# A change to a kernel

A Trainium2 kernel in raw Bass. Each change is traced through the code before it is run; then its result is given, and at the end why.

## The inputs

The reference program's inputs, by name, type and shape:

~~~text
L0_attn_x: float32 [16, 256, 128]
L0_attn_ln_g: float32 [128]
L0_attn_ln_b: float32 [128]
L0_attn_w_qkv: float32 [1024, 128]
L0_attn_w_out: float32 [128, 512]
L0_ffn_router_w: float32 [128, 8]
L0_ffn_router_b: float32 [8]
L0_ffn_sw1: float32 [128, 256]
L0_ffn_sb1: float32 [256]
L0_ffn_sw2: float32 [256, 128]
L0_ffn_sb2: float32 [128]
L0_ffn_rw1: float32 [8, 128, 256]
L0_ffn_rb1: float32 [8, 256]
L0_ffn_rw2: float32 [8, 256, 128]
L0_ffn_rb2: float32 [8, 128]
L1_attn_ln_w: float32 [128]
L1_attn_ln_b: float32 [128]
L1_attn_uv_w: float32 [640, 128]
L1_attn_uv_b: float32 [640]
L1_attn_gamma: float32 [2, 128]
L1_attn_beta: float32 [2, 128]
L1_attn_w: float32 [127]
L1_attn_o_w: float32 [128, 256]
L1_attn_o_b: float32 [128]
L1_ffn_gate_w: float32 [32, 128]
L1_ffn_gate_bias: float32 [32]
L1_ffn_expert_gate: float32 [32, 64, 128]
L1_ffn_expert_up: float32 [32, 64, 128]
L1_ffn_expert_down: float32 [32, 128, 64]
L1_ffn_shared_gate: float32 [128, 128]
L1_ffn_shared_up: float32 [128, 128]
L1_ffn_shared_down: float32 [128, 128]
~~~

## The kernel

This version passes the check below. Parts that the changes do not touch are left out, as marked.

~~~python
from contextlib import ExitStack
import numpy as np
import concourse.bass as bass
from concourse import mybir
F32 = mybir.dt.float32
F32R = mybir.dt.float32r
BF16 = mybir.dt.bfloat16
ALU = mybir.AluOpType
ACT = mybir.ActivationFunctionType
AX_X = mybir.AxisListType.X
P = 128
SEQS, SEQ, D = 16, 256, 128
# ... lines 13 to 15 left out
STEPS = SEQS // G
LAST = STEPS - 1
# ... lines 18 to 54 left out
        self.engine, self.met = engine, {}
# ... lines 56 to 59 left out
def two_layers(nc, A, out):
    pe, act, dve, pool, sp = nc.tensor, nc.scalar, nc.vector, nc.gpsimd, nc.sync
    with ExitStack() as ctx:
# ... lines 63 to 78 left out
        for name, whole in (("wqk", wqk_whole), ("wv", wv_whole), ("uvw", uvw_whole)):
# ... lines 80 to 181 left out
        scratch1 = nc.dram_tensor("scratch1", (E1, TOK), F32).ap()
# ... lines 183 to 197 left out
        def columns1(s):
            return yc[1 if s == LAST else 0]
# ... lines 200 to 211 left out
            "y0_turned", "z0_turned", "y1_turned", "z1_turned"))
        Y0_HIGH, Y0_LOW, Y1_COLS, Y1_HIGH, Y1_LOW = (event(n) for n in (
            "y0_high", "y0_low", "y1_cols", "y1_high", "y1_low"))
        Z0_HIGH, Z0_COLS, Z0_LOW, Z1_HIGH, Z1_COLS, Z1_LOW = (event(n) for n in (
            "z0_high", "z0_cols", "z0_low", "z1_high", "z1_cols", "z1_low"))
        WQK_SPLIT, WV_SPLIT, UVW_SPLIT = event("wqk_split"), event("wv_split"), event("uvw_split")
        PROJECTED, SWAPPED, STRAIGHT, TURNED_K, TURNED_Q, ROPED_K, ROPED = (event(n, PAIRS) for n in (
            "projected", "swapped", "straight", "turned_k", "turned_q", "roped_k", "roped"))
        VALUES, VALUE_ROWS = event("values", TILES), event("value_rows", TILES)
        SCORES, MAXIMA, INVERTED, WEIGHED, OUT_COLS = (event(n, UNITS) for n in (
            "scores", "maxima", "inverted", "weighed", "out_cols"))
        EXPS, TRANSPOSED, PT = (event(n, 2 * UNITS) for n in ("exps", "transposed", "pt"))
        DEN_TURNED, DEN_COPIED, NORMALISED = event("den_turned"), event("den_copied"), event("normalised", PAIRS)
        LOGITS0, LOGITS0_ROWS, LOGITS0_LESS, EXP0, WEIGHTS0, WEIGHTS0_TURNED, WT0 = (event(n) for n in (
            "logits0", "logits0_rows", "logits0_less", "exp0", "weights0", "weights0_turned", "wt0"))
        UP0, GELU, DOWN0 = (event(n, 2 * (E0 + 1)) for n in ("up0", "gelu", "down0"))
        WEIGHTED0, ADDED0 = event("weighted0", E0), event("added0", E0 - 2)
        ATTENTION_OUT, JOINED0 = event("attention_out"), event("joined0")
        LAY0, ROWS0, X1, X1S = event("lay0"), event("rows0"), event("x1"), event("x1s")
        LOGITS1, TANH1, WEIGHTS1, WEIGHTS1_TURNED, WT1 = (
            event(n) for n in ("logits1", "tanh1", "weights1", "weights1_turned", "wt1"))
        UV, UV_SILU, AFFINE, SWAPPED1, TURNED1, ROPED1 = (event(n, k) for n, k in (
            ("uv", 3), ("uv_silu", 3), ("affine", 2), ("swapped1", 2), ("turned1", 2), ("roped1", 2)))
        V1, V1_BIASED, V1_SILU, QK1, KERNEL1, KV1, GATED = (event(n, 2) for n in (
            "v1", "v1_biased", "v1_silu", "qk1", "kernel1", "kv1", "gated"))
        GATE, SILU, UP, HH_WEIGHED, DOWN = (event(n, CH1 + 1) for n in (
            "gate", "silu", "up", "hh_weighed", "down"))
        HH_POOL, HH_DVE = event("hh_pool", CH1 - 2), event("hh_dve", 2)
        GATED_OUT, LAY1, ROWS1, OUT_ROWS = event("gated_out"), event("lay1"), event("rows1"), event("out_rows")
        HIGH, LOW = event("high"), event("low", 13)
        DVE_OWN, POOL_OWN = Chain(semaphore("dve_own")), Chain(semaphore("pool_own"))
        def wb_layer0(k, s):
            return WB[k], 16 * (s + 1) + 64 * max(0, s - 1)
        def wb_layer1(n, s):
            return WB[n % RING], 16 * min(s + 2, STEPS) + 64 * s + 32 * (n // RING + 1)
        def hh_event(s, c):
            if c < 0:
                return HH_WEIGHED.at(s, 0)
            return HH_POOL.at(s, c) if c < CH1 - 2 else HH_DVE.at(s, c - (CH1 - 2))
        def spread(ap, dims):
            return bass.AP(tensor=ap.tensor, offset=ap.offset, ap=[list(ap.ap[0])] + [list(d) for d in dims])
        def seqs(ap):
            return ap.rearrange("p (g t) -> p g t", g=G)
        def table(rope, i):
            return spread(rope[:, i, :], [(0, G), (1, SEQ)])
        first_loads = ["cols", "wqk", "wv", "rope0", "rw0", "gw", "w1"]
        load_order = first_loads + [n for n in weights if n not in first_loads]
        def load(engine, name):
            t, src = weights[name]
            engine.dma_start(t[tuple(slice(None) for _ in t.shape)], src).then_inc(LOADED[name], 16)
        staged = [("sgu", 0)] + [(n, c) for n in ("eg", "eu") for c in range(0, CH1, 4)]
        SPLIT_RW0, SPLIT_W1, SPLIT_STAGED = 0, 1, 4
        def staging(n):
            name, c = staged[n]
            chunks = 2 if name == "sgu" else 4
            half = gu[:, n % 2, :].rearrange("p (c k) -> p c k", k=P)[:, 0:chunks, :]
            src = A["sgu"] if name == "sgu" else A[name][:, c:c + 4, :]
            parts = [sgu[:, part, :, :] if name == "sgu" else {"eg": eg, "eu": eu}[name][:, part, c:c + 4, :]
                     for part in range(2)]
            return half, src, parts
        def sp_program():
            w = Waits(sp)
            sp.dma_start(xin[:, 0, :, :], A["x"][0]).then_inc(*X[0].one)
            for n, name in enumerate(load_order):
                if n % 2 == 0:
                    load(sp, name)
            sp.dma_start(xin[:, 1, :, :], A["x"][1]).then_inc(*X[1].one)
            def stage(n):
                if n >= 2:
# ... lines 281 to 287 stand in the diff
                    w.wait_ge(*WT0.at(s))
                for k in range(RING):
                    w.wait_ge(*(wb_layer0(k, 0) if s == 1 else wb_layer1(RING + k, s - 2)) if s else (WB[k], 0))
                if s:
                    by_token = bass.AP(tensor=scratch0.tensor, offset=0, ap=[[1, P], [P, E0 * TILES]])
                    with nc.allow_non_contiguous_dma(reason="a weight of 4 bytes goes to each row"):
# ... lines 294 to 299 stand in the diff
                for k in range(RING):
                    if s == 1:
                        w.wait_ge(*WEIGHTED0.at(0, 2 * k + 1))
                    elif s:
                        w.wait_ge(*HH_WEIGHED.at(s - 2, 1 + 2 * (RING + k) + 1))
                    src = bass.AP(tensor=scratch0.tensor, offset=2 * k * TOK,
                                  ap=[[0, P], [TOK, 2], [1, TOK]])
                    sp.dma_start(wb[:, 2 * k:2 * k + 2, :], src).then_inc(WB[k], 16)
            def weights_layer1(s, n):
                k = n % RING
                if n == 0:
                    w.wait_ge(*WT1.at(s))
                    sp.dma_start(scratch1, wt1[:, :]).then_inc(*SCRATCH1.one)
                w.wait_ge(*SCRATCH1.at(s))
                if n >= RING:
                    w.wait_ge(*HH_WEIGHED.at(s, 1 + 2 * (n - RING) + 1))
                elif s < LAST:
                    w.wait_ge(*WEIGHTED0.at(s + 1, 2 * k + 1))
                else:
                    w.wait_ge(*HH_WEIGHED.at(s - 1, 1 + 2 * (RING + k) + 1))
                for par in range(2):
                    src = bass.AP(tensor=scratch1.tensor, offset=(4 * n + par) * TOK,
                                  ap=[[0, 64], [2 * TOK, 2], [1, TOK]])
                    sp.dma_start(wb[64 * par:64 * par + 64, 2 * k:2 * k + 2, :], src).then_inc(WB[k], 16)
            def denominators(s):
                w.wait_ge(*DEN_COPIED.at(s))
                w.wait_ge(*DEN_WIDE.at(s - 1))
                sp.dma_start(scratch2, wden).then_inc(*SCRATCH2.one)
                w.wait_ge(*SCRATCH2.at(s))
                if s == 1:
                    w.wait_ge(*Z1_TURNED.at(0))
                else:
                    w.wait_ge(*GATED.at(s - 1))
                w.wait_ge(*UVW_SPLIT.at(0))
                w.wait_ge(*HH_POOL.at(s - 2))
                w.wait_ge(*HH_DVE.at(s - 2))
                w.wait_ge(*OUT.at(s - 2))
                for par in range(2):
                    src = bass.AP(tensor=scratch2.tensor, offset=par * TOK,
                                  ap=[[0, 64], [2 * TOK, PAIRS], [1, TOK]])
                    sp.dma_start(wide[64 * par:64 * par + 64, :, :], src).then_inc(*DEN_WIDE.one)
            def output(s):
                w.wait_ge(*OUT_ROWS.at(s))
                sp.dma_start(out[s], orow[:, :, :]).then_inc(*OUT.one)
            for s in range(STEPS):
                if s == 0:
                    stage(0)
                    stage(1)
                    stage(2)
                    stage(3)
                    stage(4)
# ... lines 351 to 356 stand in the diff
                    stage(6)
                denominators(s)
                if s:
                    for n in range(RING):
                        weights_layer1(s - 1, n)
                if s + 2 < STEPS:
                    w.wait_ge(*X1.at(s))
                    sp.dma_start(xin[:, s % 2, :, :], A["x"][s + 2]).then_inc(*X[s % 2].one)
# ... lines 365 to 373 stand in the diff
            w = Waits(pe)
            freed = {}
            def take(k):
                if k in freed:
                    w.wait_ge(*freed[k])
            def turn_rows(src, k, done, emptied):
                take(k)
                for t in range(TILES):
                    m = pe.transpose(bank(k)[:, t * P:(t + 1) * P], src[:, t, :], ident[:, :])
                m.then_inc(*done.one)
                freed[k] = emptied
            def long_product(k, high, low, moving):
                pe.matmul(bank(k), high, moving[:, 0, :], start=True, stop=False)
                pe.matmul(bank(k), high, moving[:, 1, :], start=False, stop=False)
                return pe.matmul(bank(k), low, moving[:, 0, :], start=False, stop=True)
            def turn_y0(s, k):
                w.wait_ge(*Y0_ROWS.at(s))
                turn_rows(y0r, k, Y0_TURNED, Y0_LOW.at(s))
            def turn_z0(s, k):
                w.wait_ge(*Z0_ROWS.at(s))
                turn_rows(z0r, k, Z0_TURNED, Z0_LOW.at(s))
            def turn_y1(s, k):
                w.wait_ge(*Y1_ROWS.at(s))
                turn_rows(y1r, k, Y1_TURNED, Y1_COLS.at(s))
            def turn_z1(s, k):
                w.wait_ge(*Z1_ROWS.at(s))
                turn_rows(z1r, k, Z1_TURNED, Z1_LOW.at(s))
            def project(s, p, k):
                w.wait_ge(*WQK_SPLIT.at(0))
                w.wait_ge(*Z0_HIGH.at(s))
                take(k)
                for part in range(2):
                    pe.matmul(bank(k), wqk[:, part, p * P:(p + 1) * P], zc[:, 0, :], start=part == 0, stop=False)
                w.wait_ge(*Z0_LOW.at(s))
                pe.matmul(bank(k), wqk[:, 0, p * P:(p + 1) * P], zc[:, 1, :],
                          start=False, stop=True).then_inc(*PROJECTED.one)
                freed[k] = (ROPED if s else STRAIGHT).at(s, p)
            def values(s, t, k):
                w.wait_ge(*WV_SPLIT.at(0))
                take(k)
                for part in range(2):
                    pe.matmul(bank(k), zc[:, 0, t * P:(t + 1) * P], wv[:, part, :], start=part == 0, stop=False)
                pe.matmul(bank(k), zc[:, 1, t * P:(t + 1) * P], wv[:, 0, :],
                          start=False, stop=True).then_inc(*VALUES.one)
                freed[k] = VALUE_ROWS.at(s, t)
            def scores(s, u):
                p, g = u // G, u % G
                banks = [score_bank(u, par) for par in range(2)]
                for b in banks:
                    take(b)
                    pe.matmul(ps[:, b, P:3 * P], short_ident[:, :],
                              mask[:, :, :].rearrange("p q k -> p (q k)"), start=True, stop=False,
                              skip_group_check=True)
                w.wait_ge(*ROPED_K.at(s, p))
                w.wait_ge(*ROPED.at(s, p))
                for qt in range(2):
                    for par, b in enumerate(banks):
                        rows = slice(64 * par, 64 * par + 64)
                        q0 = g * SEQ + qt * P
                        m = pe.matmul(ps[:, b, qt * SEQ:(qt + 1) * SEQ], qr[rows, p, q0:q0 + P],
                                      kr[rows, p, g * SEQ:(g + 1) * SEQ], start=False, stop=True,
                                      skip_group_check=True)
                m.then_inc(*SCORES.one)
                for par, b in enumerate(banks):
                    freed[b] = EXPS.at(s, 2 * u + par)
            def turn(s, u, par):
                k = TURN_BANKS[par]
                w.wait_ge(*EXPS.at(s, 2 * u + par))
# ... lines 442 to 612 left out
            def attention(s):
                first, second = s == 0, s == 1
                if first:
# ... lines 616 to 618 left out
                for u in range(UNITS):
                    if u and (second or s > 1 and u > 2):
                        weigh(s, u - 1)
                    turn(s, u, 0)
                    if u and first or u == 2 and s > 1:
# ... lines 624 to 633 left out
                    if u == 0 and second:
                        rows0(0, score_bank(0, 1))
                    if u == 5 and first:
                        turn_weights0(s, score_bank(5, 1))
                    if u == 4 and second:
                        turn_z1(0, score_bank(4, 1))
                    if u == 5 and second:
                        uv(0, 2, 0, 3)
                    if u == 6 and second:
                        uv(0, 0, 1, 4)
                        v1(0, 0, 5)
                    if u == 6 and not second:
                        up0_half(s, E0, 0)
                    if u == 7 and not second:
                        up0_half(s, E0, 1)
                if second:
# ... lines 650 to 655 left out
                if second:
# ... lines 657 to 659 left out
            def experts0(s):
                x, n, more = s - 1, s + 1, s < LAST
# ... lines 662 to 740 left out
            def experts1(s):
                x, n, more = s - 1, s + 1, s < LAST
# ... lines 743 to 817 left out
            up1(LAST, -1)
            up1(LAST, 0)
            down1(LAST, -1)
            up1(LAST, 1)
            gated_out(LAST)
            up1(LAST, 2)
            for c in range(CH1):
                down1(LAST, c)
                if c + 3 < CH1:
                    up1(LAST, c + 3)
            rows1(LAST, 4)
        def act_program():
# ... lines 830 to 848 left out
            def y1_high(s):
                w.wait_ge(*Y1_COLS.at(s))
                if s < LAST:
# ... lines 852 to 885 left out
            def exp0(s):
                w.wait_ge(*LOGITS0_LESS.at(s))
                act.activation(pr0[:, :, :], lg0[:, :, :], ACT.Exp).then_inc(*EXP0.one)
# ... lines 889 to 901 left out
                act.activation(hid[:, n % 4, :], bank(UPS0[n % 2]), ACT.Gelu,
                               bias=cols[:, C_B1 + 2 * e + c:C_B1 + 2 * e + c + 1],
                               scale=1.0).then_inc(*GELU.one)
            def lay1(s):
                w.wait_ge(*DOWN.at(s))
                act.activation(lay[:, :], bank(ACC), ACT.Identity, bias=cols[:, C_OB:C_OB + 1],
                               scale=1.0).then_inc(*LAY1.one)
            def normalise(layer, twice, s, dst, src, done):
                w.wait_ge(*SHIFT[layer].at(s))
                for t in range(TILES):
                    m = act.activation(dst[:, t, :], src[:, t, :], ACT.Identity,
                                       bias=shift[:, layer, twice, t:t + 1],
                                       scale=rstd[:, layer, twice, t:t + 1])
                m.then_inc(*done.one)
            def y0_rows(s):
                if s > 1:
                    w.wait_ge(*ADDED0.at(s - 1))
                normalise(0, 0, s, y0r, xin[:, s % 2, :, :], Y0_ROWS)
            def z0_rows(s):
                w.wait_ge(*X1S.at(s - 2))
                normalise(0, 1, s, z0r, xin[:, s % 2, :, :], Z0_ROWS)
            def y1_rows(s):
                normalise(1, 0, s, y1r, x1, Y1_ROWS)
            def z1_rows(s):
                w.wait_ge(*NORMALISED.at(s))
                normalise(1, 1, s, z1r, x1, Z1_ROWS)
            def tanh1(s, k):
                w.wait_ge(*LOGITS1.at(s))
                act.activation(er1[:, :], bank(k)[:, 0:TILES * E1], ACT.Tanh, scale=0.5).then_inc(*TANH1.one)
            def wt1_copy(s, k):
                w.wait_ge(*WEIGHTS1_TURNED.at(s))
                w.wait_ge(*SCRATCH1.at(s - 1))
                copy(wt1[:, :], bank(k)[0:E1, :], WT1)
            def uv_silu(s, c, i, dst, k):
                w.wait_ge(*UV.at(s, i))
                if s == 0 and c == 2:
                    w.wait_ge(*LOW.at(0, SPLIT_STAGED + len(staged) - 1))
                elif s == 0:
                    w.wait_ge(*WEIGHED.at(1, 6 + c))
                act.activation(dst, bank(k), ACT.Silu, bias=cols[:, C_UVB + c:C_UVB + c + 1],
                               scale=1.0).then_inc(*UV_SILU.one)
            def affine1(s):
                w.wait_ge(*UV_SILU.at(s, 0))
                w.wait_ge(*QK1.at(s - 1))
                if s == 0:
                    w.wait_ge(*V1_BIASED.at(0))
                for i in range(2):
                    act.activation(affine(s, i), bs[:, :], ACT.Identity, bias=cols[:, C_BETA + i:C_BETA + i + 1],
                                   scale=cols[:, C_GAMMA + i:C_GAMMA + i + 1]).then_inc(*AFFINE.one)
            def v1_silu(s, h):
                w.wait_ge(*V1_BIASED.at(s, h))
                act.activation(vrow[h][:, :, :], vrow[h][:, :, :], ACT.Silu).then_inc(*V1_SILU.one)
            def silu(s, c):
                w.wait_ge(*GATE.at(s, c + 1))
                if c >= 2:
                    w.wait_ge(*hh_event(s, c - 3))
                else:
                    if s < LAST:
                        w.wait_ge(*NORMALISED.at(s + 1))
                    if s:
                        w.wait_ge(*hh_event(s - 1, (14, 15, 13)[c + 1]))
                act.activation(sgl[:, (c + 1) % 3, :], bank(UPS1[2 * ((c + 1) % 2)]), ACT.Silu).then_inc(*SILU.one)
            def attention(s):
                first, second = s == 0, s == 1
                if first or second:
                    exps(s, 0, 0)
                    exps(s, 0, 1)
                for u in range(1, UNITS):
# ... lines 970 to 976 stand in the diff
                    if u == 6 and first:
                        wt0_copy(s, score_bank(5, 1))
                    if u == 5 and second:
                        z1_cols(0, score_bank(4, 1))
                    exps(s, u, 1)
                    if u == 2 and s > 1:
                        out_cols(s, 0)
                    if u == 3 and second:
                        z1_rows(0)
                if second:
                    uv_silu(0, 2, 0, bs[:, :], 3)
                    out_cols(s, 6)
                    uv_silu(0, 0, 1, ut[0][0], 4)
                    v1_silu(0, 0)
                    out_cols(s, 7)
                    denominators(s, 6)
                    uv_silu(0, 1, 2, ut[0][1], 0)
                    v1_silu(0, 1)
                    gelu(s, E0)
                    gelu_half(s, 0, 0)
                else:
                    gelu_half(s, E0, 0)
                    out_cols(s, 6)
                    gelu_half(s, E0, 1)
                    gelu_half(s, 0, 0)
                    out_cols(s, 7)
                    denominators(s, 6)
                gelu_half(s, 0, 1)
                if second:
                    affine1(0)
            def experts0(s):
                x, n, more = s - 1, s + 1, s < LAST
                if more:
                    z0_rows(n)
                gelu(s, 1)
                if more:
                    z0_cols(n, 3)
                gelu(s, 2)
                gelu(s, 3)
                if s > 1:
                    wt1_copy(x, 6)
                gelu(s, 4)
                gelu(s, 5)
                if s == 0:
                    y0_rows(n)
                gelu(s, 6)
                if more:
                    value_rows(n, 0, 3)
                if s == 0:
                    y0_high(n, 6)
                gelu(s, 7)
                if more:
                    value_rows(n, 1, 6 if s else 3)
                    value_rows(n, 2, 3 if s else 2)
                if more:
                    value_rows(n, 3, 6 if s else 3)
            def experts0_and_chain1(s):
                x, n = s - 1, s + 1
                y1_rows(x)
                gelu(s, 1)
                y1_cols(x, 3)
                z0_rows(n)
                gelu(s, 2)
                y1_high(x)
                tanh1(x, 3)
                gelu(s, 3)
                z0_cols(n, 6)
                gelu(s, 4)
                gelu(s, 5)
                gelu(s, 6)
                value_rows(n, 0, 3)
                gelu(s, 7)
                value_rows(n, 1, 3)
                value_rows(n, 2, 3)
                value_rows(n, 3, 3)
                wt1_copy(x, 3)
            def experts1(s):
                x, n, more = s - 1, s + 1, s < LAST
                silu(x, -1)
                silu(x, 0)
                if more:
                    y0_rows(n)
                silu(x, 1)
                if more:
                    y0_high(n, 3)
                silu(x, 2)
                z1_rows(s)
                silu(x, 3)
                z1_cols(s, 6)
                silu(x, 4)
                y1_rows(s)
                silu(x, 5)
                uv_silu(s, 2, 0, bs[:, :], 3)
                affine1(s)
                y1_cols(s, 6)
                silu(x, 6)
                uv_silu(s, 0, 1, ut[s][0], 2)
                uv_silu(s, 1, 2, ut[s][1], 3)
                silu(x, 7)
                tanh1(s, 2)
                silu(x, 8)
                v1_silu(s, 0)
                silu(x, 9)
                v1_silu(s, 1)
                if not more:
                    y1_high(s)
                for c in range(10, 15):
                    silu(x, c)
                if not more:
                    wt1_copy(s, 6)
                silu(x, 15)
# ... lines 1088 to 1093 stand in the diff
            act.activation(short_ident[:, :], ident[:, :], ACT.Identity).then_inc(*SHORT_IDENT.one)
            z0_rows(0)
            y0_rows(0)
            z0_cols(0, 6)
            y0_high(0, 7)
            for t, k in enumerate((4, 5, 4, 5)):
                value_rows(0, t, k)
            for s in range(STEPS):
                attention(s)
                if s == 1:
                    experts0_and_chain1(s)
                else:
                    experts0(s)
                if s:
                    experts1(s)
            for c in range(-1, CH1):
                silu(LAST, c)
            lay1(LAST)
        def dve_program():
            w = Waits(dve)
            def own(instruction):
                instruction.then_inc(*DVE_OWN.one())
                w.wait_ge(*DVE_OWN.last())
            def variance(layer, src):
                for t in range(TILES):
                    m = dve.bn_stats(stats[:, layer, t, :], src[:, t, :])
                own(m)
                for t in range(TILES):
                    m = dve.bn_aggr(mv[:, layer, t, :], stats[:, layer, t, :])
                own(m)
                dve.tensor_scalar(ve[:, layer, 0, :], mv[:, layer, :, 1], EPS, None, ALU.add)
                dve.tensor_scalar(ve[:, layer, 1, :], mv[:, layer, :, 1], 1.0 + EPS, EPS * EPS,
                                  ALU.mult, ALU.add).then_inc(*VARIANCE[layer].one)
            def variance0(s):
                w.wait_ge(*X[s % 2].at(s // 2))
                variance(0, xin[:, s % 2, :, :])
            def variance1(s):
                w.wait_ge(*X1.at(s))
                variance(1, x1)
            def shifts(layer, s):
                w.wait_ge(*RSTD[layer].at(s))
                mean = mv[:, layer, :, 0]
                dve.scalar_tensor_tensor(
                    out=shift[:, layer, :, :], in0=spread(mean, [(0, 2), (2, TILES)]), scalar=-1.0,
                    in1=rstd[:, layer, :, :], op0=ALU.mult, op1=ALU.mult).then_inc(*SHIFT[layer].one)
            def y0_low(s, k):
                w.wait_ge(*Y0_HIGH.at(s))
                dve.tensor_tensor(columns0(s)[:, 1, :], bank(k), columns0(s)[:, 0, :].bitcast(F32),
                                  ALU.subtract).then_inc(*Y0_LOW.one)
            def z0_low(s, k):
                w.wait_ge(*Z0_COLS.at(s))
                dve.tensor_tensor(zc[:, 1, :], bank(k), zc[:, 0, :].bitcast(F32), ALU.subtract).then_inc(*Z0_LOW.one)
            def z1_low(s, k):
                w.wait_ge(*Z1_COLS.at(s))
                dve.tensor_tensor(zc[:, 1, :], bank(k), zc[:, 0, :].bitcast(F32), ALU.subtract).then_inc(*Z1_LOW.one)
            def split_wqk():
                w.wait_ge(LOADED["wqk"], 16)
                own(dve.tensor_copy(wqk[:, 0, :], wqk_whole))
                dve.tensor_tensor(wqk[:, 1, :], wqk_whole, wqk[:, 0, :].bitcast(F32),
                                  ALU.subtract).then_inc(*WQK_SPLIT.one)
            def y1_low(s):
                w.wait_ge(*Y1_HIGH.at(s))
                dve.tensor_tensor(columns1(s)[:, 1, :], y1f[s], columns1(s)[:, 0, :].bitcast(F32),
                                  ALU.subtract).then_inc(*Y1_LOW.one)
            def rope_in(s, p, k):
                h = p % 2
                w.wait_ge(LOADED["rope0"], 16)
                w.wait_ge(*PROJECTED.at(s, p))
                w.wait_ge(*(ROPED.at(s, p - 2) if p >= 2 else KV1.at(s - 2)))
# ... lines 1163 to 1176 left out
            def maxima(s, u):
                first, second = score_bank(u, 0), score_bank(u, 1)
                w.wait_ge(*SCORES.at(s, u))
                w.wait_ge(*(EXPS.at(s, 2 * (u - 3) + 1) if u >= 3 else EXPS.at(s - 1)))
                parts = [(first, 0, 2)] if second == first + 1 else [(first, 0, 1), (second, 1, 1)]
# ... lines 1182 to 1230 left out
            def route0_weights(s):
                w.wait_ge(*EXP0.at(s))
                w.wait_ge(*SCRATCH0.at(s - 1))
                own(dve.tensor_reduce(sm0[:, :], pr0[:, :, :], AX_X, ALU.add))
                own(dve.reciprocal(mx0[:, :], sm0[:, :]))
                own(dve.tensor_tensor(pr0[:, :, :], pr0[:, :, :], spread(mx0[:, :], [(1, TILES), (0, E0)]),
                                      ALU.mult))
                dve.scalar_tensor_tensor(
                    out=wr0[:, :, :].rearrange("p e t -> p t e"), in0=mr0[:, :, :], scalar=TAKEN, in1=pr0[:, :, :],
                    op0=ALU.is_equal, op1=ALU.mult).then_inc(*WEIGHTS0.one)
# ... lines 1241 to 1270 left out
            def out_rows(s, k):
# ... lines 1272 to 1274 left out
                w.wait_ge(*GATED.at(min(s + 1, LAST)))
# ... lines 1276 to 1318 left out
            def v1_bias(s, h, k):
                w.wait_ge(LOADED["vb"], 16)
                w.wait_ge(*V1.at(s, h))
                w.wait_ge(*ROPED_K.at(min(s + 1, LAST)))
                dve.tensor_tensor(vrow[h][:, :, :], bank(k).rearrange("p (t e) -> p t e", e=GE),
                                  spread(vb[:, :], [(0, 2), (1, GE)]), ALU.add).then_inc(*V1_BIASED.one)
            def rope1_add(s, i):
                w.wait_ge(LOADED["rope1"], 16)
                own(dve.tensor_tensor(seqs(affine(s, i)), seqs(affine(s, i)), table(rope1, 0), ALU.mult))
                w.wait_ge(*TURNED1.at(s, i))
                dve.tensor_tensor(qa1[:, i, :], affine(s, i), qs1[:, i, :], ALU.add).then_inc(*ROPED1.one)
            r = relb[:, :, :]
            flipped = bass.AP(tensor=r.tensor, offset=r.offset + SEQ - 1,
                              ap=[list(r.ap[0]), [SEQ, 2], [-1, SEQ]])
            def kernel1(s, g, k):
                w.wait_ge(LOADED["relb"], 16)
                w.wait_ge(*QK1.at(s, g))
                own(dve.scalar_tensor_tensor(
                    out=kk[s][:, g, :, :], in0=bank(k).rearrange("p (j i) -> p j i", i=SEQ),
                    scalar=float(D) ** -0.5, in1=flipped, op0=ALU.mult, op1=ALU.add))
                dve.scalar_tensor_tensor(
                    out=kk[s][:, g, :, :], in0=kk[s][:, g, :, :], scalar=0.0, in1=kk[s][:, g, :, :],
                    op0=ALU.max, op1=ALU.mult).then_inc(*KERNEL1.one)
            def gate1(s, g, k):
                w.wait_ge(*KV1.at(s, g))
                w.wait_ge(*UV_SILU.at(s, 2))
                if s == 0:
                    w.wait_ge(*LOGITS1.at(0))
                    w.wait_ge(*Y1_LOW.at(0))
                for ec in range(2):
                    m = dve.tensor_tensor(
                        gu[:, ec, g * SEQ:(g + 1) * SEQ], bank(k)[:, ec * SEQ:(ec + 1) * SEQ],
                        ut[s][ec][:, g * SEQ:(g + 1) * SEQ], ALU.mult)
                m.then_inc(*GATED.one)
            def weighted(s, c):
                h, k = (c + 1) % len(hh), UPS1[2 * ((c + 1) % 2) + 1]
                w.wait_ge(*UP.at(s, c + 1))
                if c < 0:
                    w.wait_ge(*DOWN.at(s - 1))
                    w.wait_ge(*SILU.at(s, 0))
                    dve.tensor_tensor(hh[h], bank(k), sgl[:, 0, :], ALU.mult).then_inc(*HH_WEIGHED.one)
                    return
                if c >= 5:
                    w.wait_ge(*DOWN.at(s, c - 5))
                w.wait_ge(*wb_layer1(c // 2, s))
                dve.tensor_tensor(hh[h], bank(k), wb[:, c % (2 * RING), :], ALU.mult).then_inc(*HH_WEIGHED.one)
                if c >= CH1 - 2:
                    w.wait_ge(*SILU.at(s, c + 1))
                    w.wait_ge(*HH_WEIGHED.at(s, c + 1))
                    dve.tensor_tensor(hh[h], hh[h], sgl[:, (c + 1) % 3, :], ALU.mult).then_inc(*HH_DVE.one)
            def split_high(high, whole):
                dve.tensor_copy(high, whole).then_inc(*HIGH.one)
            def attention(s):
                first, second = s == 0, s == 1
                if first:
                    maxima(s, 0)
                    maxima(s, 1)
                    route0_logits(0, 6)
                    rope_out(s, 1, 3)
                    rope_in(s, 3, 1)
                for u in range(UNITS):
                    pt_copy(s, u, 0)
                    pt_copy(s, u, 1)
                    if u < UNITS - 2:
                        maxima(s, u + 2)
                    if u == 0 and s > 1:
                        out_rows(s - 2, 1)
                    invert(s, u)
                    if u == 0 and second:
                        x1_rows(0, score_bank(0, 1))
# ... lines 1389 to 1395 stand in the diff
                    if u == 2 and first:
                        route0_less(s)
                    if u == 4 and first:
                        route0_weights(s)
                    if u == 5 and first:
                        variance0(1)
                    if u == 4 and second:
                        z1_low(0, score_bank(4, 1))
                    if u == 6 and second:
                        v1_bias(0, 0, 5)
                if second:
                    v1_bias(0, 1, 2)
                    variance0(2)
                if first:
                    shifts(0, 1)
            def experts0(s):
                x, n, first, more = s - 1, s + 1, s == 0, s < LAST
                if s > 1:
                    route1_mask(x)
                    route1_top(x)
                    route1_weights(x)
                if more:
                    z0_low(n, 3)
                weigh0(s, 0)
                if more:
                    rope_in(n, 0, 2)
                weigh0(s, 1)
                if more:
                    rope_in(n, 1, 3)
                    rope_out(n, 0, 2)
                weigh0(s, 2)
                if more:
                    rope_in(n, 2, 6)
                    rope_out(n, 1, 3)
                weigh0(s, 3)
                if more:
                    rope_in(n, 3, 2)
                    rope_out(n, 2, 6)
                weigh0(s, 4)
                if more:
                    rope_out(n, 3, 2)
                if first:
                    y0_low(n, 6)
                weigh0(s, 5)
                weigh0(s, 6)
                if first:
                    route0_logits(n, 6)
                    route0_top(n)
                    route0_less(n)
                join0(s)
                if first:
                    maxima(n, 0)
                weigh0(s, 7)
                lay0(s)
                if first:
                    maxima(n, 1)
            def experts0_and_chain1(s):
                x, n = s - 1, s + 1
                swap1(x, 0)
                swap1(x, 1)
                shifts(0, n)
                rope1_add(x, 0)
                rope1_add(x, 1)
                weigh0(s, 0)
                kernel1(x, 0, 6)
                kernel1(x, 1, 2)
                weigh0(s, 1)
                y1_low(x)
# ... lines 1464 to 1472 left out
                route1_top(x)
                weigh0(s, 4)
                rope_in(n, 1, 2)
                rope_out(n, 0, 6)
                route1_weights(x)
                rope_out(n, 1, 2)
                weigh0(s, 5)
                rope_in(n, 2, 6)
                weigh0(s, 6)
                rope_in(n, 3, 2)
                rope_out(n, 2, 6)
                join0(s)
                weigh0(s, 7)
                lay0(s)
                rope_out(n, 3, 2)
            def experts1(s):
                x, n, more = s - 1, s + 1, s < LAST
                weighted(x, -1)
                x1_rows(s, 6)
                weighted(x, 0)
                variance1(s)
                weighted(x, 1)
                if more:
                    y0_low(n, 3)
                weighted(x, 2)
                shifts(1, s)
                weighted(x, 3)
                z1_low(s, 6)
                weighted(x, 4)
                if more:
                    route0_logits(n, 2)
                if s + 2 < STEPS:
                    variance0(s + 2)
                weighted(x, 5)
                weighted(x, 6)
                if s + 2 < STEPS:
                    shifts(0, s + 2)
                swap1(s, 0)
                swap1(s, 1)
                weighted(x, 7)
                v1_bias(s, 0, 6)
                rope1_add(s, 0)
                weighted(x, 8)
                v1_bias(s, 1, 3)
                rope1_add(s, 1)
                weighted(x, 9)
                route1_scores(s)
                weighted(x, 10)
                kernel1(s, 0, 6)
                kernel1(s, 1, 2)
                route1_groups(s)
                weighted(x, 11)
                if more:
                    route0_top(n)
                    route0_less(n)
                else:
                    route1_mask(s)
                weighted(x, 12)
                gate1(s, 0, 3)
                gate1(s, 1, 6)
                if not more:
                    route1_top(s)
                weighted(x, 13)
                if not more:
                    route1_weights(s)
                weighted(x, 14)
                if more:
                    maxima(n, 0)
                weighted(x, 15)
# ... lines 1542 to 1547 stand in the diff
            split_wqk()
            z0_low(0, 6)
            rope_in(0, 0, 2)
            rope_in(0, 1, 3)
            y0_low(0, 7)
            rope_out(0, 0, 2)
            dve.wait_ge(LOADED["rw0"], 16)
            split_high(rw0[:, 0, :], rw0_whole[:, :])
            rope_in(0, 2, 0)
            for s in range(STEPS):
                attention(s)
                if s == 1:
                    experts0_and_chain1(s)
                else:
                    experts0(s)
                if s:
                    experts1(s)
            out_rows(LAST - 1, 1)
            for c in range(-1, CH1):
                weighted(LAST, c)
            out_rows(LAST, 4)
        def pool_program():
            w = Waits(pool)
            def own(instruction):
                instruction.then_inc(*POOL_OWN.one())
                w.wait_ge(*POOL_OWN.last())
            def constants():
                own(pool.memset(ident[:, :], 0.0))
                pool.affine_select(out=ident[:, :], in_=ident[:, :], compare_op=ALU.not_equal, fill=1.0,
                                   base=0, pattern=[[-1, P]], channel_multiplier=1).then_inc(*IDENT.one)
                pool.memset(half_power[:, :, :], -0.5)
                own(pool.memset(mask[:, :, :], 0.0))
                for qt, sign in enumerate((1, -1)):
                    m = pool.affine_select(out=mask[:, qt, :], in_=mask[:, qt, :], compare_op=ALU.is_ge,
                                           fill=MASKED, base=0, pattern=[[-sign, P]],
                                           channel_multiplier=sign)
                m.then_inc(*CONSTANTS.one)
            def power(layer, s):
                w.wait_ge(*VARIANCE[layer].at(s))
                pool.tensor_tensor(rstd[:, layer, :, :], ve[:, layer, :, :], half_power[:, :, :],
                                   ALU.pow).then_inc(*RSTD[layer].one)
            def rope_turn(s, p):
                h = p % 2
                w.wait_ge(LOADED["rope0"], 16)
                w.wait_ge(*SWAPPED.at(s, p))
                w.wait_ge(*SCORES.at(s - 1))
                pool.tensor_tensor(seqs(kr[:, p, :]), seqs(qks[:, h, :]), table(rope0, 1),
                                   ALU.mult).then_inc(*TURNED_K.one)
                pool.tensor_tensor(seqs(qr[:, p, :]), seqs(qks[:, h, :]), table(rope0, 3),
                                   ALU.mult).then_inc(*TURNED_Q.one)
            def normalise(s, p):
                w.wait_ge(*DEN_WIDE.at(s))
                w.wait_ge(*OUT_COLS.at(s))
                pool.tensor_tensor(atc[:, p, :], atc[:, p, :], wide[:, p, :], ALU.mult).then_inc(*NORMALISED.one)
            def add0(s, e):
                w.wait_ge(*WEIGHTED0.at(s, e))
                if e > 1:
                    w.wait_ge(*ADDED0.at(s, e - 2))
                pool.tensor_tensor(acc0, acc0, out0[s][e % 2], ALU.add).then_inc(*ADDED0.one)
            def gate_hidden(s, c):
                h = (c + 1) % len(hh)
                w.wait_ge(*HH_WEIGHED.at(s, c + 1))
                w.wait_ge(*SILU.at(s, c + 1))
                pool.tensor_tensor(hh[h], hh[h], sgl[:, (c + 1) % 3, :], ALU.mult).then_inc(*HH_POOL.one)
            def rope1_turn(s, i):
                w.wait_ge(LOADED["rope1"], 16)
                w.wait_ge(*SWAPPED1.at(s, i))
                pool.tensor_tensor(seqs(qs1[:, i, :]), seqs(qs1[:, i, :]), table(rope1, 1),
                                   ALU.mult).then_inc(*TURNED1.one)
# ... lines 1617 to 1673 left out
            def experts0(s):
                n, more = s + 1, s < LAST
# ... lines 1676 to 1732 left out
            def experts1(s):
# ... lines 1734 to 1746 left out
                if s < LAST:
# ... lines 1748 to 1763 left out
            shortcut(LAST)
            for c in range(CH1 - 2):
                gate_hidden(LAST, c)
# ... lines 1767 to 1815 left out
    two = lambda a: t(a).reshape(CH1, 2 * HID1, D).transpose(2, 0, 1)
# ... lines 1817 to 1852 left out
~~~

## The check

Each version is built for the chip and then run in the instruction-level simulator with its race detector on. The run must end, and the outputs must be finite and agree with the reference within bounds. A version can fail by a data race, a semaphore race, a deadlock, NaN or inf, wrong values, a read of memory that it has not written, or a refusal by the build. The simulator fills memory that was never written with NaN and refuses most reads of bytes that still belong to an earlier tile.

## Change 1, to the kernel above

~~~diff
--- before.py
+++ after.py
@@ -281,7 +281,7 @@
                     w.wait_ge(*LOW.at(0, SPLIT_STAGED + n - 2))
                 half, src, _ = staging(n)
                 sp.dma_start(half, src).then_inc(STAGED[n % 2], 16)
-            def weights_layer0(s):
+            def weights_layer0_out(s):
                 if s:
                     w.wait_ge(*WEIGHTS0.at(s))
                 else:
@@ -294,6 +294,7 @@
                         sp.dma_start(by_token, wr0[:, :, :].rearrange("p e t -> p (e t)")).then_inc(*SCRATCH0.one)
                 else:
                     sp.dma_start(scratch0, wt0[:, :]).then_inc(*SCRATCH0.one)
+            def weights_layer0(s):
                 w.wait_ge(*SCRATCH0.at(s))
                 if s == 0:
                     w.wait_ge(*LOW.at(0, SPLIT_W1 + 2))
@@ -351,6 +352,9 @@
                 if s == 1:
                     stage(7)
                     stage(8)
+                weights_layer0_out(s)
+                if s > 1:
+                    output(s - 2)
                 weights_layer0(s)
                 if s == 0:
                     stage(5)
@@ -365,9 +369,9 @@
                 if s:
                     for n in range(RING, 2 * RING):
                         weights_layer1(s - 1, n)
-                    output(s - 1)
             for n in range(2 * RING):
                 weights_layer1(LAST, n)
+            output(LAST - 1)
             output(LAST)
             sp.wait_ge(*OUT.at(LAST))
         def pe_program():
@@ -970,7 +974,7 @@
                     exps(s, u, 0)
                     if u > 2 or u == 2 and s < 2:
                         out_cols(s, u - 2)
-                    if u == 1 and not first:
+                    if u == 1 and second:
                         exp0(s)
                     if u == 4 and first:
                         exp0(s)
@@ -1088,6 +1092,7 @@
                 if more:
                     y1_high(s)
                     exps(n, 0, 0)
+                    exp0(n)
                     exps(n, 0, 1)
                 lay1(x)
             w.wait_ge(*IDENT.at(0))
@@ -1389,7 +1394,7 @@
                         variance1(0)
                     if u == 2 and second:
                         shifts(1, 0)
-                    if u == 1 and not first:
+                    if u == 1 and second:
                         route0_weights(s)
                     if u == 1 and first:
                         route0_top(s)
@@ -1542,6 +1547,7 @@
                 y1_low(s)
                 if more:
                     maxima(n, 1)
+                    route0_weights(n)
             dve.wait_ge(*CONSTANTS.at(0))
             variance0(0)
             shifts(0, 0)
~~~

### Trace

1. The hunks in diff order.
- SP: `weights_layer0` is cut in two. `weights_layer0_out(s)` keeps the WEIGHTS0/WT0 wait, the WB waits and the DMA to `scratch0` (SCRATCH0). `weights_layer0(s)` keeps the SCRATCH0 wait and the reads into `wb`.
- SP loop: `weights_layer0_out(s)`, then `output(s - 2)` for s > 1, stand before `weights_layer0(s)`.
- SP tail: `output(s - 1)` leaves the loop; `output(LAST - 1)` stands before `output(LAST)`.
- ACT attention: `exp0(s)` at u == 1 only for s == 1.
- ACT `experts1`: `exp0(n)` between `exps(n, 0, 0)` and `exps(n, 0, 1)`; `lg0`, `pr0`, EXP0.
- DVE attention: `route0_weights(s)` at u == 1 only for s == 1.
- DVE `experts1`: `route0_weights(n)` after `maxima(n, 1)`; `pr0`, `sm0`, `mx0`, `wr0`, WEIGHTS0.

2. Are the counts right? The code's 512-column banks and its eight calls to `weigh0` fit G = 2, STEPS = 8, LAST = 7, E0 = 8, RING = 4. `exp0` runs at s = 0 (u == 4), s = 1 (u == 1), then n = 2..7 from `experts1(1..6)`, where `more` holds. That is eight, in order. `route0_weights` runs for the same eight values. Old outputs were 0..6 from iterations 1..7, then 7. New outputs are 0..5 from iterations 2..7, then 6 and 7. Each event is signalled once per step, in order.

3. Can early `exp0(n)` read an unfinished `lg0` or spoil `pr0`? It waits `LOGITS0_LESS.at(s)` with s = n. DVE does `route0_top(n)` and `route0_less(n)` after `weighted(x, 11)` in the same `experts1`, so the data exists. The preceding reader of `pr0` is `route0_weights(n - 1)`, which ran earlier on DVE than that `route0_less(n)`; for n = 2 it ran in `attention(1)`. The LOGITS0_LESS signal therefore stands after that reader on DVE's strict FIFO. Closed.

4. Do ACT and DVE block each other at the end of `experts1`? ACT: `y1_high(s)`, `exps(n, 0, 0)`, `exp0(n)`, `exps(n, 0, 1)`. DVE: `maxima(n, 0)`, `weighted(x, 15)`, ..., `y1_low(s)`, `maxima(n, 1)`, `route0_weights(n)`. `exp0(n)` needs only DVE work before `maxima(n, 0)`. `maxima(n, 1)` needs `SCORES.at(n, 1)` and `EXPS.at(n - 1)`, the previous step's exponentials. `route0_weights(n)` needs EXP0, which does not depend on later DVE work. No cycle.

5. Is `wr0` overwritten while its DMA still reads? `route0_weights(n)` waits `SCRATCH0.at(n - 1)`. For n = 2, SP iteration 1 issued that DMA once WEIGHTS0(1) came, in attention(1). For n = 7 it belongs to iteration 6 and needs WEIGHTS0(6), from `experts1(5)`. The wait covers completion and its signal is upstream. The three intermediate DVE writes still go through `own`. Closed.

6. Is DRAM `scratch0` rewritten under its readers? The WB loop moved with the write. At s = 2, `wb_layer1(4 + k, 0)` gives 16·2 + 0 + 64 = 96: two layer-0 loads and four layer-1 loads of 16. At s = 7 it gives 16·7 + 64·5 + 64 = 496, every load issued so far on that ring slot. So all reads of step s - 1 have landed, and `SCRATCH0.at(s)` still precedes the new reads. The Trainium skill's DMA page makes the full completion count the ordering needed between dependent DMAs; these waits supply it.

7. Does `output(s - 2)` block SP for ever? At s = 2, `out_rows(0, 1)` runs in DVE `attention(2)` at u == 0, behind `route0_weights(2)`, whose SCRATCH0(1) is already issued. That work needs no `wb` load of step 2, which is consumed by `weigh0(2, ...)` later. `denominators(2)` waits `OUT.at(0)`, issued just above it. At s = 7 the pair is `output(5)` and `OUT.at(5)`. At s = 1, `OUT.at(-1)` asks for no output. No cycle.

8. Does the tail hang? `weights_layer1(7, 7)` waits for `HH_WEIGHED.at(7, 8)`, from `weighted(7, 7)`. DVE runs `out_rows(6, 1)` and the weighted products before `out_rows(7, 4)`. `out_rows(6)` can reuse `orow` because `output(5)` was issued in iteration 7. `output(6)` follows the last load, and `out_rows(7)` comes after the weighted products, so SP reaches `output(6)` without needing it.

9. Is `orow` safe while `output(6)` is late? Lines 1272 to 1274 are left out, so the explicit WAR wait is not visible. The old issue of `output(6)` did not itself order completion before `out_rows(7)`, and no waits were removed from `out_rows`. `wide` still has its printed OUT wait. No new unordered access is shown.

10. New operands: both moved functions keep their engines and SBUF operands, and nothing is allocated. Aliases of `pr0` and `wr0` declared in the omitted lines cannot be checked. The riskiest new access is the early `wr0` write, closed by `w.wait_ge(*SCRATCH0.at(s - 1))`. The forecast is a pass.

Verdict before the run: it passes the check (chance of passing: 87 in 100).

### Result

The version failed with a data race.

~~~text
RaceCondition: Single-core race (core 0)
WRITE(scratch1) without proper synchronization with prior op READ(scratch1) that updates s_wb3 to 560, but this WRITE only waited on s_wb3 >= 544. Both are SDMA packets (numbered per (queue, engine) ring, over the whole run, in the order their producers registered them): prior is packets on HWDGE queue of SP (qSPDynamicHW) engines 0,1,2,3,4,5,6,7,8,9,10,11,12,13,14,15 (#214 on engine 0); current is packets on HWDGE queue of SP (qSPDynamicHW) engines 0,1,2,3,4,5,6,7,8,9,10,11,12,13,14,15 (#216 on engine 0): the two DMAs spray these bytes over their engines differently (or the simulator does not [cut]
Prior Instruction I-473 :  SP DMACopy wait:S[s_hh_weighed]>=111 out=[dt.float32@wb_set+3072:[[4096, 64], [512, 2], [1, 512]]] in=[dt.float32@scratch1_set+14336:[[0, 64], [1024, 2], [1, 512]]] queue=qSPDynamicHW mode=Copy oob_is_err=True cce_op=AluOpType.bypass single_packet=False ant_dge_precooked=False  update:S[s_wb3]+=16
Current Instruction I-476 :  SP DMACopy wait:S[s_wt1]>=8 out=[dt.float32@scratch1_set:[[512, 32], [1, 512]]] in=[dt.float32@wt1_set:[[512, 32], [1, 512]]] queue=qSPDynamicHW mode=Copy oob_is_err=True cce_op=AluOpType.bypass single_packet=False ant_dge_precooked=True  update:S[s_scratch1]+=16
~~~

## Trying a fix

The message sets a rewrite of `scratch1`, after `s_wt1` reached 8, against a read of it that brings `s_wb3` to 560. The writer is `weights_layer1(LAST, 0)`; the reader is the first half of `weights_layer1(6, 7)`, whose second half brings 576. The rewrite follows `weighted(6, 13)`, but only `weighted(6, 14)` waits for `wb_layer1(7, 6)`, 128 + 384 + 64 = 576; `HH_WEIGHED.at(6, 8)` covers 544. Formerly `output(6)` stood between, and its OUT_ROWS wait followed all of step 6's products. Moving `output(LAST - 1)` behind the loads set the fault off. Earlier steps keep the WB waits in `weights_layer0_out`; the tail has none. It needs the four counts before the rewrite. Waiting there keeps the output late, where moving it back would undo that line.

~~~diff
--- before.py
+++ after.py
@@ -370,4 +370,6 @@
                     for n in range(RING, 2 * RING):
                         weights_layer1(s - 1, n)
+            for k in range(RING):
+                w.wait_ge(*wb_layer1(RING + k, LAST - 1))
             for n in range(2 * RING):
                 weights_layer1(LAST, n)
~~~

Each ring slot has exactly 576 increments issued when the loop ends, so the four waits cover every read of `scratch1` from step 6, both halves included, and need no later work. That closes the race without a new cycle. The remaining risk is a left-out line that waits for `OUT.at(6)` before the products of step 7, which would deadlock against the late `output(6)`, or an order that the old output wait supplied elsewhere. Both look unlikely. Chance of passing: 88 in 100.

The patched version passed the check.

The pass confirms that waiting for the last step-6 loads before the rewrite of `scratch1` suffices, and that the late `output(LAST - 1)` causes no deadlock in the simulator; the patched version was not run on a chip. The patch cures the fault and keeps the change whole. Only the wait on `WB[3]` adds order: `weighted(6, 13)` and the products before it, ahead of WT1(7), already cover the other three slots.

## Why change 1 failed

The rule comes from the Trainium skill's DMA page: nothing orders DMAs across the 16 engines except the completion semaphore. Within one queue of one engine a later write does come after an earlier read, but both DMAs here run on 16 engines, and each of the 64 destination partitions reads the same rows of `scratch1`, so a row can be read on one engine and rewritten on another. The rewrite therefore has to follow the full counts of those reads. Before the change SP had those counts ahead of the tail's rewrite through the `OUT_ROWS` wait in `output(6)`. In iterations 2 to 7 the WB loop in `weights_layer0_out(s)` asks for them directly.

On a chip. New weights could be read for old ones, although the read is issued well before the write, so the overlap is likely rare (not run).

The trace in hindsight. Step 8 held the place and asked only whether the tail hangs. It noted that "`output(6)` follows the last load" without asking what SP had learned from `w.wait_ge(*OUT_ROWS.at(s))`. Step 6 tested DRAM reuse for `scratch0` only; no step tested `sp.dma_start(scratch1, wt1[:, :])`. Step 9 then claimed "No new unordered access is shown", having looked at `orow`, `wide` and the waits inside `out_rows`, not at the wait that moved with `output`.

Two printed places pointed to the fault: the position of `route1_weights(s)` among the calls of `weighted` in DVE's `experts1`, and `w.wait_ge(*wb_layer1(c // 2, s))`, which shows the slot and count that each product asks for. The PE code between `route1_weights` and `WEIGHTS1_TURNED` is left out, so that link of the chain to WT1 is read from the event names; the message's 544 agrees with it. Step 10 accordingly named the wrong risk. The recounted 96 and 496 in step 6 are right, as are the counts of eight in step 2. Step 7's answer that `output(s - 2)` does not block SP holds too.

To carry over. When a block with waits is moved on its issuing engine, list what those waits also proved for the instructions it used to precede, and recheck each buffer that these reuse, the loop's tail included, where per-iteration waits may be absent.
